# Attention phase: per-head sums of squares moved to the scalar engine's accumulator, and the value-state decay rewritten to touch only each head's own blocks

A Trainium2 kernel in raw Bass, reviewed for correctness before it was run.

## The reference

~~~python
import numpy as np
import jax
import jax.numpy as jnp
def _softmax(x, axis=-1):
    return jax.nn.softmax(x, axis=axis)
def _gelu(x):
    return jax.nn.gelu(x, approximate=True)
def _silu(x):
    return jax.nn.silu(x)
def _sigmoid(x):
    return jax.nn.sigmoid(x)
def _layernorm(x, axis=-1, eps=1e-05):
    m = jnp.mean(x, axis=axis, keepdims=True)
    v = jnp.var(x, axis=axis, keepdims=True)
    return (x - m) / jnp.sqrt(v + eps)
def _scatter_add(tgt, idx, src, axis=0):
    return tgt.at[idx].add(src)
def _segment_sum(src, seg, n):
    return jax.ops.segment_sum(src, seg, n)
kernel_name = 'mk_macaron_d1_jaxref_r4_484ca6'
def setup_inputs(seed: int=0):
    np.random.seed(seed)
    _w = jnp.asarray
    def _L0_attn_setup():
        import jax, jax.numpy as jnp
        import numpy as np
        B, T, D = (4, 512, 256)
        H = 4
        K = D // H
        V = D // H
        M = 64
        GATE_LOGIT_NORMALIZER = 8.0
        NORM_EPS = 1e-05
        def _swish(x):
            return x * jax.nn.sigmoid(x)
        def _gsa_recurrence(q, k, v, s, g, scale):
            b, t, h, dk = q.shape
            dv = v.shape[-1]
            m = s.shape[-1]
            def step(carry, inp):
                hk, hv = carry
                q_t, k_t, v_t, s_t, g_t = inp
                ge = jnp.exp(g_t)
                hk = hk * ge[:, :, None, :] + k_t[..., :, None] * s_t[..., None, :]
                logits = jnp.einsum('bhk,bhkm->bhm', q_t * scale, hk)
                p = jax.nn.softmax(logits, axis=-1)
                hv = hv * ge[..., :, None] + s_t[..., :, None] * v_t[..., None, :]
                o_t = jnp.einsum('bhm,bhmv->bhv', p, hv)
                return ((hk, hv), o_t)
            init = (jnp.zeros((b, h, dk, m), q.dtype), jnp.zeros((b, h, m, dv), q.dtype))
            xs = tuple((jnp.moveaxis(a, 1, 0) for a in (q, k, v, s, g)))
            _, o = jax.lax.scan(step, init, xs)
            return jnp.moveaxis(o, 0, 1)
        key = jax.random.key(seed)
        ks = jax.random.split(key, 6)
        sc = lambda n: 1.0 / np.sqrt(n)
        return {'x': jax.random.normal(ks[0], (B, T, D), jnp.float32), 'Wq': jax.random.normal(ks[1], (D, H * K), jnp.float32) * sc(D), 'Wk': jax.random.normal(ks[2], (D, H * K), jnp.float32) * sc(D), 'Wv': jax.random.normal(ks[3], (D, H * V), jnp.float32) * sc(D), 'Wf': jax.random.normal(ks[4], (D, H * M), jnp.float32) * sc(D), 'g_norm_w': jnp.ones((V,), jnp.float32), 'Wo': jax.random.normal(ks[5], (H * V, D), jnp.float32) * sc(H * V)}
    _L0_attn_in = _L0_attn_setup()
    def _L0_ffn_setup():
        import jax, jax.numpy as jnp
        import numpy as np
        D_MODEL, D_FF, D2, DL = (256, 1024, 64, 64)
        D1 = D_FF // D2
        BATCH, SEQ = (2, 256)
        KERNEL_SCALE = D2 ** 0.5
        key = jax.random.key(seed)
        ks = jax.random.split(key, 7)
        xav = lambda k, shape, fan: jax.random.normal(k, shape, jnp.float32) * (2.0 / sum(fan)) ** 0.5
        x = jax.random.normal(ks[0], (BATCH, SEQ, D_MODEL), jnp.float32)
        m1 = xav(ks[1], (D_MODEL, DL), (D_MODEL, DL))
        m2 = xav(ks[2], (DL, D1, D2), (DL, D_FF))
        mb = jax.random.normal(ks[3], (D1, D2), jnp.float32)
        w1 = xav(ks[4], (D_MODEL, D1, D2), (D_MODEL, D_FF))
        w2 = xav(ks[5], (D2, D1, D_MODEL), (D_FF, D_MODEL)) * KERNEL_SCALE
        b2 = jax.random.normal(ks[6], (D_MODEL,), jnp.float32)
        return {'x': x, 'm1': m1, 'm2': m2, 'mb': mb, 'w1': w1, 'w2': w2, 'b2': b2}
    _L0_ffn_in = _L0_ffn_setup()
    _d = {'L0_attn_x': _L0_attn_in['x'], 'L0_attn_Wq': _L0_attn_in['Wq'], 'L0_attn_Wk': _L0_attn_in['Wk'], 'L0_attn_Wv': _L0_attn_in['Wv'], 'L0_attn_Wf': _L0_attn_in['Wf'], 'L0_attn_g_norm_w': _L0_attn_in['g_norm_w'], 'L0_attn_Wo': _L0_attn_in['Wo'], 'L0_ffn_m1': _L0_ffn_in['m1'], 'L0_ffn_m2': _L0_ffn_in['m2'], 'L0_ffn_mb': _L0_ffn_in['mb'], 'L0_ffn_w1': _L0_ffn_in['w1'], 'L0_ffn_w2': _L0_ffn_in['w2'], 'L0_ffn_b2': _L0_ffn_in['b2']}
    _x0 = _d['L0_attn_x']
    _d['L0_attn_x'] = jax.random.normal(jax.random.fold_in(jax.random.key(seed), 1), (32, 512, 256), dtype=_x0.dtype)
    del _x0
    return _d
def reference(L0_attn_x, L0_attn_Wq, L0_attn_Wk, L0_attn_Wv, L0_attn_Wf, L0_attn_g_norm_w, L0_attn_Wo, L0_ffn_m1, L0_ffn_m2, L0_ffn_mb, L0_ffn_w1, L0_ffn_w2, L0_ffn_b2):
    def _L0_attn_ref(x, Wq, Wk, Wv, Wf, g_norm_w, Wo):
        import jax, jax.numpy as jnp
        import numpy as np
        B, T, D = (4, 512, 256)
        H = 4
        K = D // H
        V = D // H
        M = 64
        GATE_LOGIT_NORMALIZER = 8.0
        NORM_EPS = 1e-05
        def _swish(x):
            return x * jax.nn.sigmoid(x)
        def _gsa_recurrence(q, k, v, s, g, scale):
            b, t, h, dk = q.shape
            dv = v.shape[-1]
            m = s.shape[-1]
            def step(carry, inp):
                hk, hv = carry
                q_t, k_t, v_t, s_t, g_t = inp
                ge = jnp.exp(g_t)
                hk = hk * ge[:, :, None, :] + k_t[..., :, None] * s_t[..., None, :]
                logits = jnp.einsum('bhk,bhkm->bhm', q_t * scale, hk)
                p = jax.nn.softmax(logits, axis=-1)
                hv = hv * ge[..., :, None] + s_t[..., :, None] * v_t[..., None, :]
                o_t = jnp.einsum('bhm,bhmv->bhv', p, hv)
                return ((hk, hv), o_t)
            init = (jnp.zeros((b, h, dk, m), q.dtype), jnp.zeros((b, h, m, dv), q.dtype))
            xs = tuple((jnp.moveaxis(a, 1, 0) for a in (q, k, v, s, g)))
            _, o = jax.lax.scan(step, init, xs)
            return jnp.moveaxis(o, 0, 1)
        b, t, d = x.shape
        q = _swish((x @ Wq).reshape(b, t, H, K))
        k = _swish((x @ Wk).reshape(b, t, H, K))
        v = (x @ Wv).reshape(b, t, H, V)
        f = jax.nn.log_sigmoid((x @ Wf).reshape(b, t, H, M)) / GATE_LOGIT_NORMALIZER
        s = 1.0 - jnp.exp(f)
        o = _gsa_recurrence(q, k, v, s, f, scale=K ** (-0.5))
        o = o * jax.lax.rsqrt(jnp.mean(o * o, axis=-1, keepdims=True) + NORM_EPS) * g_norm_w
        return o.reshape(b, t, H * V) @ Wo
    def _L0_ffn_ref(x, m1, m2, mb, w1, w2, b2):
        import jax, jax.numpy as jnp
        import numpy as np
        D_MODEL, D_FF, D2, DL = (256, 1024, 64, 64)
        D1 = D_FF // D2
        BATCH, SEQ = (2, 256)
        KERNEL_SCALE = D2 ** 0.5
        x_shape = x.shape
        xf = x.reshape(-1, x_shape[-1])
        d1 = w1.shape[1]
        lr = xf @ m1
        mask_logits = jnp.einsum('bl,lxy->bxy', lr, m2) + mb
        quant_mask = jnp.argmax(mask_logits, axis=-1)
        w1p = jnp.transpose(w1, (1, 2, 0))
        w2p = jnp.transpose(w2, (1, 0, 2))
        j = jnp.arange(d1)[None, :]
        w = w1p[j, quant_mask]
        mid = jnp.einsum('ai,aji->aj', xf, w)
        relu = jax.nn.relu(mid)
        v = w2p[j, quant_mask]
        res = jnp.einsum('ai,aij->aj', relu, v) + b2
        return res.reshape(x_shape)
    x = L0_attn_x
    x = x + 0.5 * _L0_ffn_ref(_layernorm(x, axis=-1), L0_ffn_m1, L0_ffn_m2, L0_ffn_mb, L0_ffn_w1, L0_ffn_w2, L0_ffn_b2)
    x = x + _L0_attn_ref(_layernorm(x, axis=-1), L0_attn_Wq, L0_attn_Wk, L0_attn_Wv, L0_attn_Wf, L0_attn_g_norm_w, L0_attn_Wo)
    x = x + 0.5 * _L0_ffn_ref(_layernorm(x, axis=-1), L0_ffn_m1, L0_ffn_m2, L0_ffn_mb, L0_ffn_w1, L0_ffn_w2, L0_ffn_b2)
    return x
_drawn_inputs = setup_inputs
def setup_inputs(seed=0):
    import zlib
    import numpy as np
    out = dict(_drawn_inputs(seed))
    spreads = {'L0_attn_g_norm_w': (1.0, 0.2)}
    factors = {'L0_attn_Wq': 8.0, 'L0_attn_Wk': 8.0}
    for name, (base, spread) in spreads.items():
        noise = np.random.default_rng([zlib.crc32(name.encode()), seed]).standard_normal(out[name].shape)
        drawn = base * np.exp(spread * noise) if base else spread * noise
        out[name] = jnp.asarray(drawn.astype(out[name].dtype))
    for name, factor in factors.items():
        out[name] = (out[name] * factor).astype(out[name].dtype)
    return out
~~~

## The kernel before

This version passed the check below.

Parts that the change does not touch are left out, as marked.

~~~python
from contextlib import ExitStack
import concourse.bass as bass
from concourse import mybir
P = 128
BLOCK = 32
class Tile:
    def __init__(self, n0, base, tiles, i=None, unroll=2):
        self.n = n0 if i is None else i * unroll + n0
        self.row = self.n - base
        self.slot = n0 % 2
        self.half = n0 // 2 if i is None else i * (unroll // 2) + n0 // 2
        self.ring = n0 % 4
        self.chunk = (n0 - base) % 4
        self.quarter = n0 // 4 if i is None else i * (unroll // 4) + n0 // 4
        self.seq = (n0 - base) // 4 if i is None else i * (unroll // 4) + (n0 - base) // 4
        self.last = base + tiles
    def has(self, lag):
        return not isinstance(self.n, int) or 0 <= self.n - lag < self.last
def after(eng, sem, tile, lag=0):
    if tile.has(lag):
        eng.wait_ge(sem, tile.n + (1 - lag))
def after_dma(eng, sems, tile, lag=0):
# ... lines 23 to 62 left out
def build(nc, a, out, tiles, d_model, d_ff, d2, d_low, heads):
    f32, f16, bf16 = mybir.dt.float32, mybir.dt.float16, mybir.dt.bfloat16
    ALU = mybir.AluOpType
    ACT = mybir.ActivationFunctionType
    AX = mybir.AxisListType
    KD = d_model // P
    KF = d_ff // P
    GROUPS = d_ff // d2
    BANK = 512
    EPS = 1e-5
    S_LOW = 64.0
    S_UP = 64.0
    S_DOWN = 16.0
    FFN_SCALE = 0.5 / (S_UP * S_DOWN)
    FLOOR = -3.0e38
    FAR_BELOW = -(2.0 ** 40)
    S_ATT = 64.0
    HD = d_model // heads
    PAIRS = d_model // P
    CHUNKS = 4
    GATE = 1.0 / 8.0
    QK_SCALE = float(HD) ** -0.5
    MIDDLE = P // 2
    ctx = ExitStack()
    with ctx:
        def sb(name, shape, dt=f32):
            return ctx.enter_context(nc.sbuf_tensor(name, shape, dt))
        def sem(name):
            return ctx.enter_context(nc.semaphore(name))
# ... lines 92 to 95 left out
        banks = ctx.enter_context(nc.psum_tensor("banks", [P, 8 * BANK], f32))
# ... lines 97 to 140 left out
        MASKS = 5 + P // HD
        masks_zeroed, masks_made, wo_scaled = sem("masks_zeroed"), sem("masks_made"), sem("wo_scaled")
        class Norm:
# ... lines 144 to 175 left out
            def centre(self, pool, t):
                after(pool, self.moments_made, t)
                nc.gpsimd.tensor_tensor(self.var_eps[:, t.slot], self.moments[:, t.slot, 1:2], eps_col[:, 0:1],
                                        ALU.add).then_inc(self.var_eps_made, 1)
                after(pool, self.var_eps_made, t)
                nc.gpsimd.tensor_tensor(self.rstd[:, t.slot], self.var_eps[:, t.slot], minus_half[:, 0:1],
# ... lines 182 to 212 left out
        with ExitStack() as staging:
            def st(name, shape, dt=f32):
                return staging.enter_context(nc.sbuf_tensor(name, shape, dt))
# ... lines 216 to 262 left out
            def make_ffn_consts(pool):
# ... lines 264 to 274 left out
                nc.gpsimd.memset(eps_col[:, :], EPS).then_inc(norm_consts_set, 1)
                nc.gpsimd.memset(eps_sum_col[:, :], EPS * HD).then_inc(norm_consts_set, 1)
                nc.gpsimd.memset(restart[:, :], 0.0).then_inc(ident_zeroed, 1)
                pool.wait_ge(ident_zeroed, 1)
                nc.gpsimd.memset(restart[:, 0:d_ff:d2], FLOOR).then_inc(ident_made, 1)
                pool.wait_ge(norm_consts_set, 3)
            def make_attention_consts(pool):
# ... lines 282 to 295 left out
                pool.wait_ge(masks_made, 4)
                nc.gpsimd.tensor_scalar(ramp16[:, :], tri_f[:, :], GATE, None, ALU.mult).then_inc(masks_made, 1)
                nc.gpsimd.memset(own_head[:, :], 0.0).then_inc(masks_zeroed, 1)
                pool.wait_ge(masks_zeroed, 4)
                for h in range(P // HD):
# ... lines 301 to 328 left out
            def rest_of_low_rank_in(dve):
                dve.wait_ge(highs_made, 1)
                for k in range(KD):
                    last = nc.vector.scalar_tensor_tensor(twice(m1_hl[:, 1])[:, k],
                                                          m1_f[:, k].broadcast_to([P, 2, d_low]), S_LOW,
                                                          twice(m1_hl[:, 0])[:, k], ALU.mult, ALU.subtract)
                last.then_inc(lows_made, 1)
            def first_parts_of_bias(dve):
                dve.wait_ge(loaded["mb"], 16)
                nc.vector.tensor_scalar(mb_parts[:, 0], mb_f[:, :], S_LOW, None, ALU.mult).then_inc(mb_chain, 1)
                dve.wait_ge(mb_chain, 1)
                nc.vector.scalar_tensor_tensor(mb_rest[:, 0], mb_f[:, :], S_LOW, mb_parts[:, 0],
                                               ALU.mult, ALU.subtract).then_inc(mb_chain, 1)
            def rest_of_low_rank_out(dve):
                dve.wait_ge(mb_chain, 2)
# ... lines 344 to 352 left out
            def rest_of_up(dve):
                dve.wait_ge(highs_made, 3)
                nc.vector.scalar_tensor_tensor(w1_hl[:, 1], w1_f[:, :, :], S_UP, w1_hl[:, 0],
                                               ALU.mult, ALU.subtract).then_inc(lows_made, 1)
            def rest_of_down(dve):
                dve.wait_ge(highs_made, 4)
                nc.vector.scalar_tensor_tensor(w2_hl[:, 1], w2_f[:, :, :], S_DOWN, w2_hl[:, 0],
                                               ALU.mult, ALU.subtract).then_inc(lows_made, 1)
            def scale_out_weights(dve):
                dve.wait_ge(loaded["wo"], 16 * KD)
                dve.wait_ge(loaded["g"], 16 * KD)
                nc.vector.tensor_tensor(wo_f[:, :, :], wo_f[:, :, :], g_f[:, :, :].broadcast_to([P, KD, d_model]),
                                        ALU.mult).then_inc(wo_scaled, 1)
            def rest_of_attention(dve):
                dve.wait_ge(highs_made, 6)
                nc.vector.scalar_tensor_tensor(wqkfv_hl[:, 1],
                                               wqkfv_f[:, :, :, :].rearrange("p k n d -> p k (n d)"), S_ATT,
                                               wqkfv_hl[:, 0], ALU.mult, ALU.subtract).then_inc(lows_made, 1)
                dve.wait_ge(highs_made, 7)
                nc.vector.scalar_tensor_tensor(wo_hl[:, 1], wo_f[:, :, :], S_ATT, wo_hl[:, 0],
                                               ALU.mult, ALU.subtract).then_inc(lows_made, 1)
        def three(dst, left, right, blocks):
            last = None
# ... lines 376 to 385 left out
        def ffn_phase(src, dst, base, starts_at, low_ps, res_ps, projected=None):
            src_t = src.rearrange("(t p) d -> t p d", p=P)
            dst_t = dst.rearrange("(t p) d -> t p d", p=P)
            UNROLL, LONGEST_LAG = (4 if projected is not None else 8), 4
            D = d_model
            PER_BANK = BANK // P
# ... lines 392 to 436 left out
            def on_gpsimd(pool):
                def add_bias(t):
# ... lines 439 to 441 left out
                    nc.gpsimd.tensor_tensor(x_res[:, t.slot], x_res[:, t.slot], half_b2[:, :],
                                            ALU.add).then_inc(res_biased, 1)
                stages = [(add_bias, -1), (lambda t: norm.low(pool, t), 3), (lambda t: norm.centre(pool, t), 5)]
                def gate_low(t):
# ... lines 446 to 505 left out
            def on_vector(dve):
                groups = runmax[:, :].rearrange("p (g d) -> p g d", g=GROUPS)
                def first_max(t):
# ... lines 509 to 512 left out
                    nc.vector.tensor_tensor_scan(runmax[:, :], restart[:, :], logits_ps[:, :], FLOOR,
                                                 ALU.add, ALU.max).then_inc(runmax_made, 1)
                def reached(t):
                    after(dve, runmax_made, t)
# ... lines 517 to 535 left out
                def finish(t):
# ... lines 537 to 541 left out
                    nc.vector.scalar_tensor_tensor(x_out[:, t.slot],
                                                   res_ps, FFN_SCALE,
                                                   x_res[:, t.slot], ALU.mult, ALU.add).then_inc(out_made, 1)
                def blocks_of_x1(t):
                    after(dve, norm.stats_made, t, lag=-8)
# ... lines 547 to 568 left out
            def on_tensor(pe):
                def mask_logits(t):
# ... lines 571 to 581 left out
                    for c in range(2):
# ... lines 583 to 585 left out
                        last = nc.tensor.matmul(logits_ps[:, cols], low_h1[:, t.slot], m2_low_mb[:, cols],
                                                start=False, stop=True)
                    last.then_inc(logits_done, 1)
                def up(t):
                    if is_first(t) and in_first:
# ... lines 591 to 607 left out
                def pick(t):
# ... lines 609 to 611 left out
                    for c in range(KF):
                        cols = slice(c * P, (c + 1) * P)
                        last = nc.tensor.matmul(mid_ps[t.slot][:, cols], unpicked[:, t.slot, cols],
                                                far_ident[:, :], start=False, stop=True,
                                                skip_group_check=True)
                    last.then_inc(mid_picked, 1)
                def low_rank(t):
                    if is_first(t) and in_first:
# ... lines 620 to 631 left out
                def down(t):
# ... lines 633 to 635 left out
                    elif is_first(t):
                        pe.wait_ge(S["o_raw_made"], tiles)
                        pe.wait_ge(S["att_res_added"], tiles)
                    after(pe, mid_low_made, t)
# ... lines 640 to 670 left out
        def attention_phase(src, projected, dst, starts_at):
# ... lines 672 to 674 left out
            D = d_model
# ... lines 676 to 715 left out
            res_loaded, x_res, x_out = pair("att_res_loaded"), att_x_res, att_x_out
            def heads_of(ap):
                return ap.rearrange("p (h m) -> p h m", h=heads)
            def pairs_of(ap):
# ... lines 720 to 722 left out
            LATER = range(1, CHUNKS)
            EARLIER = range(0, CHUNKS - 1)
# ... lines 725 to 733 left out
            def on_sync(sp):
# ... lines 735 to 751 left out
                def move_o(t):
                    after(sp, S["o_turned"], t)
                    for b in range(P // BLOCK):
                        rows = slice(b * BLOCK, (b + 1) * BLOCK)
                        sp.dma_start(oT_32[:, t.slot, :, rows], o_blocks[rows, t.slot]).then_inc(o_moved[t.slot], 16)
                def begin():
# ... lines 758 to 762 left out
                def finish_stores():
                    for s in range(2):
                        sp.wait_ge(att_stored[s], 16 * tiles // 2)
                return Phase([(load_residual, -4), (load_qkv, 2), (load_gates, 4), (load_mixed, 4), (store, -5),
                              (move_o, -3)],
                             tiles, base, UNROLL, LONGEST_LAG, starts_at, begin, finish_stores)
            def on_gpsimd(pool):
                def is_first(t):
                    return isinstance(t.n, int) and t.n == 0
                def own_decay(t):
                    if t.chunk:
                        after_chunk(pool, S["decay_rows_made"], t, LATER)
                        after_chunk(pool, S["Hk_made"], t, LATER, lag=4)
                        nc.gpsimd.tensor_tensor(
                            pairs_of(decay_own[:, t.ring]), pairs_of(decay_rows[:, t.ring]),
                            own_head[:, :].rearrange("p (a c) -> p a c", a=1).broadcast_to([P, PAIRS, P]),
                            ALU.mult).then_inc(S["decay_own_made"], 1)
                def weight(t):
                    after(pool, S["prob_made"], t)
                    after(pool, S["PtT_done"], t, lag=2)
                    nc.gpsimd.tensor_tensor(Pt[:, t.slot], prob[:, t.slot], expG[:, t.ring],
                                            ALU.mult).then_inc(S["Pt_made"], 1)
                def rms(t):
                    after(pool, S["o_sum_made"], t)
                    nc.gpsimd.tensor_tensor(o_sum_eps[:, t.slot], o_sum[:, t.slot],
                                            eps_sum_col[:, :].broadcast_to([P, heads]),
                                            ALU.add).then_inc(S["o_sum_eps_made"], 1)
                    after(pool, S["o_sum_eps_made"], t)
                    nc.gpsimd.tensor_tensor(o_rms[:, t.slot], o_sum_eps[:, t.slot],
                                            minus_half[:, :].broadcast_to([P, heads]),
                                            ALU.pow).then_inc(S["o_rms_made"], 1)
                    after(pool, S["o_rms_made"], t)
                    after(pool, S["o_turned"], t, lag=2)
                    nc.gpsimd.tensor_tensor(heads_of(o_norm[:, t.slot]), heads_of(o_raw[:, t.slot]),
                                            per_head(o_rms[:, t.slot]), ALU.mult).then_inc(S["o_norm_made"], 1)
                def o_low(t):
                    after(pool, S["o_high_made"], t)
                    nc.gpsimd.tensor_tensor(oT[:, t.slot, 1], oT_32[:, t.slot], oT[:, t.slot, 0], ALU.subtract
                                            ).then_inc(S["o_low_made"], 1)
                return Phase([(rms, -2), (weight, 0), (own_decay, 2), (o_low, -4)],
                             tiles, base, UNROLL, LONGEST_LAG, starts_at)
            def on_scalar(act):
                def exp_sums(t):
# ... lines 806 to 809 left out
                    after(act, S["Pt_made"], t, lag=4)
                    nc.scalar.activation(expG[:, t.ring], G_ps, ACT.Exp).then_inc(S["expG_made"], 1)
                    if t.chunk:
                        after_chunk(act, S["decay_own_made"], t, LATER, lag=4)
                        nc.scalar.activation(decay_rows[:, t.ring], decay_ps, ACT.Exp
                                             ).then_inc(S["decay_rows_made"], 1)
                        after_chunk(act, S["decay_col_done"], t, LATER)
                        after_chunk(act, S["Hv_made"], t, LATER, lag=4)
                        nc.scalar.activation(decay_col[:, t.ring], col_ps, ACT.Exp
                                             ).then_inc(S["decay_col_made"], 1)
                def evacuate_T(t):
                    after(act, S["T_done"], t)
                    after(act, S["B_done"], t, lag=4)
                    nc.scalar.activation(kT_StT[:, t.ring],
                                         bank_T[:, :].rearrange("p (n a t) -> p n a t", n=2, a=PAIRS),
                                         ACT.Copy).then_inc(S["T_made"], 1)
                def softmax_exp(t):
                    after(act, S["minus_top_made"], t)
                    after(act, S["Pt_made"], t, lag=2)
                    after(act, S["inv_total_made"], t, lag=2)
                    for h in range(heads):
                        cols = slice(h * HD, (h + 1) * HD)
                        last = nc.scalar.activation(prob[:, t.slot, cols], logit[:, t.slot, cols], ACT.Exp,
                                                    bias=minus_top[:, t.slot, h:h + 1],
                                                    accum_out=total[:, t.slot, h:h + 1])
                    last.then_inc(S["prob_made"], 1)
                def evacuate_PtT(t):
                    after(act, S["PtT_done"], t)
                    after(act, S["o_done"], t, lag=2)
                    nc.scalar.activation(PtT[:, t.slot], pairs_of(PtT_ps), ACT.Copy).then_inc(S["PtT_made"], 1)
                def square(t):
                    after(act, S["o_raw_made"], t)
                    after(act, S["o_sum_made"], t, lag=2)
                    nc.scalar.activation(o_sq[:, t.slot], o_raw[:, t.slot], ACT.Square
                                         ).then_inc(S["o_sq_made"], 1)
                def o_high(t):
                    after_moves(act, o_moved, t)
                    after(act, S["proj_done"], t, lag=2)
                    nc.scalar.activation(oT[:, t.slot, 0], oT_32[:, t.slot], ACT.Copy
                                         ).then_inc(S["o_high_made"], 1)
                return Phase([(evacuate_PtT, -1), (evacuate_T, 1), (square, -2),
                               (softmax_exp, 0), (o_high, -4), (exp_sums, 2)],
                             tiles, base, UNROLL, LONGEST_LAG, starts_at)
            def on_vector(dve):
                def make_St(t):
                    after(dve, S["expnG_made"], t)
                    after_ring_dma(dve, gates_loaded, t)
                    after(dve, S["o_done"], t, lag=4)
                    nc.vector.scalar_tensor_tensor(St[:, t.ring], gates[:, t.ring, 1], 1.0, expnG[:, t.slot],
                                                   ALU.subtract, ALU.mult, reverse0=True
                                                   ).then_inc(S["St_made"], 1)
                def mask_AB(t):
                    if isinstance(t.n, int) and t.n == 0:
                        dve.wait_ge(masks_made, MASKS)
                    has_A, has_B = t.has(0), t.has(2)
                    which = slice(0 if has_A else 1, 2 if has_B else 1)
                    count = which.stop - which.start
                    after(dve, S["A_done"], t)
                    after(dve, S["B_done"], t, lag=2)
                    after(dve, S["L_done"], t, lag=2)
                    after(dve, S["o_done"], t, lag=4)
                    nc.vector.tensor_tensor(
                        masked[:, t.slot, :, which].rearrange("p z b (a t) -> p z (b a) t", a=PAIRS),
                        pair_ps[:, :, which].rearrange("p z b (a t) -> p z (b a) t", a=PAIRS),
                        causal[:, :].rearrange("p (z b t) -> p z b t", z=1, b=1
                                               ).broadcast_to([P, 2, count * PAIRS, P]),
                        ALU.mult).then_inc(S["AB_masked"], 1)
                def scale_logits(t):
                    after(dve, S["L_done"], t)
                    after(dve, S["expG_made"], t)
                    after(dve, S["prob_made"], t, lag=2)
                    nc.vector.scalar_tensor_tensor(logit[:, t.slot], L_ps, QK_SCALE,
                                                   expG[:, t.ring], ALU.mult, ALU.mult
                                                   ).then_inc(S["logit_made"], 1)
                    after(dve, S["logit_made"], t)
                    nc.vector.tensor_reduce(minus_top[:, t.slot], heads_of(logit[:, t.slot]), AX.X, ALU.max,
                                            negate=True).then_inc(S["minus_top_made"], 1)
                def invert_totals(t):
                    after(dve, S["prob_made"], t)
                    nc.vector.reciprocal(inv_total[:, t.slot], total[:, t.slot]
                                         ).then_inc(S["inv_total_made"], 1)
                def add_states(t):
                    if t.chunk == CHUNKS - 1:
                        return
                    after_chunk(dve, S["update_done"], t, EARLIER)
                    update = bank_state[:, :].rearrange("p (n a c) -> p n a c", n=2, a=PAIRS)
                    if t.chunk:
                        after_chunk(dve, S["Hk_made"], t, LATER)
                        after_chunk(dve, S["Hv_made"], t, LATER)
                        nc.vector.tensor_tensor(state_sum[:, :, :, :], state[:, t.slot], update, ALU.add
                                                ).then_inc(S["state_sum_made"], 1)
                    else:
                        nc.vector.tensor_copy(state_sum[:, :, :, :], update).then_inc(S["state_sum_made"], 1)
                def decay_Hk(t):
                    if t.chunk:
                        after_chunk(dve, S["decay_own_made"], t, LATER)
                        after_chunk(dve, S["state_sum_made"], t, EARLIER, lag=1)
                        after(dve, S["L_done"], t, lag=2)
                        nc.vector.tensor_tensor(state[:, t.slot, 0], state_sum[:, 0],
                                                pairs_of(decay_own[:, t.ring]), ALU.mult
                                                ).then_inc(S["Hk_made"], 1)
                def decay_Hv(t):
                    if t.chunk:
                        after_chunk(dve, S["decay_col_made"], t, LATER)
                        after_chunk(dve, S["state_sum_made"], t, EARLIER, lag=1)
                        after(dve, S["o_done"], t, lag=2)
                        for a in range(PAIRS):
                            last = nc.vector.scalar_tensor_tensor(
                                state[:, t.slot, 1, a], state_sum[:, 1, a], decay_col[:, t.ring, a:a + 1],
                                own_head[:, :], ALU.mult, ALU.mult)
                        last.then_inc(S["Hv_made"], 1)
                def divide_o(t):
                    after(dve, S["o_done"], t)
                    after(dve, S["inv_total_made"], t)
                    after(dve, S["o_norm_made"], t, lag=2)
                    nc.vector.tensor_tensor(heads_of(o_raw[:, t.slot]), heads_of(o_ps),
                                            per_head(inv_total[:, t.slot]), ALU.mult
                                            ).then_inc(S["o_raw_made"], 1)
                def sum_squares(t):
                    after(dve, S["o_sq_made"], t)
                    nc.vector.tensor_reduce(o_sum[:, t.slot], heads_of(o_sq[:, t.slot]), AX.X, ALU.add
                                            ).then_inc(S["o_sum_made"], 1)
                def turn_o(t):
                    after(dve, S["o_norm_made"], t)
                    after(dve, S["o_low_made"], t, lag=2)
                    nc.vector.transpose(o_blocks[:, t.slot], o_norm[:, t.slot]).then_inc(S["o_turned"], 1)
                def finish(t):
                    after(dve, S["proj_done"], t)
                    after_dma(dve, res_loaded, t)
                    after_dma(dve, att_stored, t, lag=2)
                    nc.vector.scalar_tensor_tensor(x_out[:, t.slot], out_ps, HD ** 0.5 / S_ATT,
                                                   x_res[:, t.slot], ALU.mult, ALU.add
                                                   ).then_inc(S["att_res_added"], 1)
                return Phase([(divide_o, -2), (decay_Hv, 0), (sum_squares, -2), (scale_logits, 0),
                               (mask_AB, 1, 2), (finish, -5), (add_states, 0), (decay_Hk, 1), (turn_o, -3),
                               (invert_totals, 0), (make_St, 2)],
                             tiles, base, UNROLL, LONGEST_LAG, starts_at)
            def on_tensor(pe):
                def is_first(t):
                    return isinstance(t.n, int) and t.n == 0
                def transpose_kSt(t):
                    if is_first(t):
                        pe.wait_ge(runmax_made, tiles)
                    after_ring_dma(pe, qkv_loaded, t)
                    after(pe, S["St_made"], t)
                    after(pe, S["T_made"], t, lag=1)
                    for n, rows in enumerate((qkv[:, t.ring, 1], St[:, t.ring])):
                        for a in range(PAIRS):
                            at = (n * PAIRS + a) * P
                            last = nc.tensor.transpose(bank_T[:, at:at + P], rows[:, a * P:(a + 1) * P],
                                                       ident32[:, :])
                    last.then_inc(S["T_done"], 1)
                def head_products(which, left, right, done):
                    for z in range(2):
                        rows = slice(z * HD, (z + 1) * HD)
                        for a in range(PAIRS):
                            last = nc.tensor.matmul(pair_ps[:, z, which, a * P:(a + 1) * P],
                                                    left(rows, a), right(rows, a), start=True, stop=True)
                    last.then_inc(done, 1)
                def products_A(t):
                    if is_first(t):
                        pe.wait_ge(mid_low_made, tiles)
                    after(pe, S["T_made"], t)
                    after(pe, S["AB_masked"], t, lag=1)
# ... lines 974 to 980 left out
                def with_state(t, dst, left, which, made, inner, right, done):
                    after_chunk(pe, made, t, LATER)
                    for a in range(PAIRS):
                        if t.chunk:
                            nc.tensor.matmul(dst[:, a * P:(a + 1) * P], left[:, a],
                                             state[:, t.slot, which, a], start=True, stop=True)
                        for z in range(2):
                            at = a * P + z * HD
                            last = nc.tensor.matmul(dst[:, at:at + HD], inner[:, z, a * P:(a + 1) * P],
                                                    right[:, at:at + HD], start=(t.chunk == 0),
                                                    stop=True,
                                                    skip_group_check=True)
                    last.then_inc(done, 1)
                def logits(t):
                    after(pe, S["AB_masked"], t)
# ... lines 996 to 999 left out
                def read_out(t):
                    if is_first(t):
                        pe.wait_ge(swish_made, tiles)
                    pe.wait_ge(S["AB_masked"], t.n + 3)
                    after(pe, S["o_raw_made"], t, lag=1)
                    after(pe, S["att_res_added"], t, lag=4)
                    with_state(t, o_ps, PtT[:, t.slot], 1, S["Hv_made"], masked[:, t.slot, :, 1],
                               qkv[:, t.ring, 2], S["o_done"])
                def update_states(t):
                    if t.chunk < CHUNKS - 1:
                        after_last_chunk(pe, S["state_sum_made"], t, EARLIER, lag=1)
                        k, v = qkv[:, t.ring, 1], qkv[:, t.ring, 2]
                        for n, (left, right) in enumerate(((k, St[:, t.ring]), (St[:, t.ring], v))):
                            for a in range(PAIRS):
                                cols = slice(a * P, (a + 1) * P)
                                at = (n * PAIRS + a) * P
                                last = nc.tensor.matmul(bank_state[:, at:at + P], left[:, cols], right[:, cols],
                                                        start=True, stop=True)
                        last.then_inc(S["update_done"], 1)
                def log_gate_sums(t):
                    if is_first(t):
# ... lines 1021 to 1026 left out
                    for part in range(2):
                        last = nc.tensor.matmul(G_ps, ramp16[:, :], now[:, part],
                                                start=(part == 0), stop=(part == 1))
                    if t.chunk:
                        after_ring_dma(pe, mixed_loaded, t)
                        between = halves_of(mixed[:, t.ring])
                        for part in range(2):
                            last = nc.tensor.matmul(decay_ps, ones16[:, :], between[:, part],
                                                    start=(part == 0), stop=(part == 1))
                    last.then_inc(S["G_done"], 1)
                    if t.chunk:
                        after(pe, S["logit_made"], t, lag=2)
                        after_last_chunk(pe, S["decay_col_made"], t, LATER, lag=1)
                        for a in range(PAIRS):
                            for part in range(2):
                                last = nc.tensor.matmul(col_ps[:, a:a + 1],
                                                        between[:, part, a * P:(a + 1) * P], ones16[:, 0:1],
                                                        start=(part == 0), stop=(part == 1))
                        last.then_inc(S["decay_col_done"], 1)
                def project_out(t):
                    if is_first(t):
                        pe.wait_ge(highs_made, 7)
                        pe.wait_ge(lows_made, 6)
                    after(pe, S["o_low_made"], t)
                    after(pe, S["o_raw_made"], t, lag=-3)
                    after(pe, S["att_res_added"], t, lag=1)
                    three(out_ps, lambda p, k: oT[:, t.slot, p, k], lambda p, k: wo_hl[:, p, k],
                          KD).then_inc(S["proj_done"], 1)
                def transpose_Pt(t):
                    after(pe, S["Pt_made"], t)
                    after(pe, S["PtT_made"], t, lag=1)
                    for a in range(PAIRS):
                        last = nc.tensor.transpose(PtT_ps[:, a * P:(a + 1) * P], Pt[:, t.slot, a * P:(a + 1) * P],
                                                   ident32[:, :])
                    last.then_inc(S["PtT_done"], 1)
                return Phase([(transpose_kSt, 1), (logits, 0), (products_A, 1),
                              (products_B, -1), (project_out, -5), (update_states, 0), (log_gate_sums, 2),
                              (read_out, -1), (transpose_Pt, 0)],
                             tiles, base, UNROLL, LONGEST_LAG, starts_at)
            return on_sync, on_gpsimd, on_scalar, on_vector, on_tensor
        res_loaded, out_stored, att_stored = pair("res_loaded"), pair("out_stored"), pair("att_stored")
        qk_projected, vf_projected = sem("qk_projected"), sem("vf_projected")
        swish_made, vf_scaled = sem("swish_made"), sem("vf_scaled")
        qkvf_stored, qkvf_ps = pair("qkvf_stored"), bank(7)
        gates_stored = four("gates_stored")
        def halves_of(gates):
            return gates[:, 0].bitcast(f16).rearrange("p (n d) -> p n d", n=2)
        S = {n: sem(n) for n in (
            "gate_abs", "gate_exp", "gate_ln", "gate_logsig", "gate_high", "gate_low",
            "G_done", "expG_made", "expnG_made", "decay_rows_made", "decay_own_made",
            "decay_col_done", "decay_col_made", "St_made", "T_done", "T_made",
            "A_done", "B_done", "AB_masked", "L_done", "logit_made", "minus_top_made", "prob_made",
            "inv_total_made", "Pt_made", "PtT_done", "PtT_made",
            "update_done", "state_sum_made", "Hk_made", "Hv_made",
            "o_done", "o_raw_made", "o_sq_made", "o_sum_made", "o_sum_eps_made", "o_rms_made",
            "o_norm_made", "o_turned", "o_high_made", "o_low_made",
            "proj_done", "att_res_added")}
        low_done, low_high_made = sem("low_done"), sem("low_high_made")
        low_h1_made, low_low_made = sem("low_h1_made"), sem("low_low_made")
        logits_done, runmax_made, step_made = sem("logits_done"), sem("runmax_made"), sem("step_made")
        unpicked_made, mid_picked = sem("unpicked_made"), sem("mid_picked")
        mid_high_made, mid_low_made = sem("mid_high_made"), sem("mid_low_made")
        res_done, res_biased, out_made = sem("res_done"), sem("res_biased"), sem("out_made")
        x1 = nc.dram_tensor("x1", [tiles * P, d_model], f32, kind="Internal").ap()
        x2 = nc.dram_tensor("x2", [tiles * P, d_model], f32, kind="Internal").ap()
        projected = nc.dram_tensor("projected", [tiles, P, 3, d_model], f32, kind="Internal").ap()
        gates_d = nc.dram_tensor("gates_d", [tiles * P, 2, d_model], f32, kind="Internal").ap()
        gates_by_tile = gates_d.rearrange("(t p) n d -> t p n d", p=P)
        ATTENTION_AT = tiles + 3
        SECOND_AT = ATTENTION_AT + tiles + 3
        sync_1, gpsimd_1, scalar_1, vector_1, tensor_1 = ffn_phase(
            a["x"], x1, 0, 0, bank(0)[:, d_model:d_model + P], bank(0)[:, 0:d_model], projected)
        sync_2, gpsimd_2, scalar_2, vector_2, tensor_2 = attention_phase(x1, projected, x2, ATTENTION_AT)
        sync_3, gpsimd_3, scalar_3, vector_3, tensor_3 = ffn_phase(
            x2, out, tiles, SECOND_AT, bank(0)[:, 0:P], bank(7)[:, 0:d_model])
        with nc.Block() as block:
            @block.sync
            def _(sp):
                flow(sp, sync_1(sp), sync_2(sp), sync_3(sp))
            @block.gpsimd
            def _(pool):
                flow(pool, gpsimd_1(pool), gpsimd_2(pool), gpsimd_3(pool))
            @block.scalar
            def _(act):
                flow(act, scalar_1(act), scalar_2(act), scalar_3(act))
# ... lines 1112 to 1117 left out
INPUTS = {
# ... lines 1119 to 1122 left out
def kernel(**inputs):
# ... lines 1124 to 1129 left out
    for short, name in INPUTS.items():
# ... lines 1131 to 1135 left out
        a[short] = nc.dram_tensor(f"in_{name}", arr.shape, _mybir.dt.from_np(arr.dtype), kind="ExternalInput").ap()
    tokens, d_model = arrays["in_L0_attn_x"].shape
    d_low, groups, d2 = arrays["in_L0_ffn_m2"].shape
    heads = d_model // arrays["in_L0_attn_g_norm_w"].shape[0]
    out = nc.dram_tensor("out", (tokens, d_model), _mybir.dt.float32, kind="ExternalOutput").ap()
    build(nc, a, out, tokens // P, d_model, groups * d2, d2, d_low, heads)
    r = _run(nc, [arrays], core_ids=[0])
    return r.results[0]["out"].reshape(shape)
~~~

## The change

The change takes work off the vector engine in the attention phase. The sum of squares for the output RMS norm now comes from the `accum_out` of four per-head `Square` activations, so the vector reduction and the `o_sq_made` semaphore go away. `decay_Hv` no longer multiplies by the `own_head` mask. It scales only the diagonal head blocks with two `tensor_tensor` instructions, and relies on a one-time `memset` to keep the off-diagonal blocks of the value state at zero.

~~~diff
--- before.py
+++ after.py
@@ -836,19 +836,22 @@
                 def evacuate_PtT(t):
                     after(act, S["PtT_done"], t)
                     after(act, S["o_done"], t, lag=2)
                     nc.scalar.activation(PtT[:, t.slot], pairs_of(PtT_ps), ACT.Copy).then_inc(S["PtT_made"], 1)
-                def square(t):
+                def square_sums(t):
                     after(act, S["o_raw_made"], t)
-                    after(act, S["o_sum_made"], t, lag=2)
-                    nc.scalar.activation(o_sq[:, t.slot], o_raw[:, t.slot], ACT.Square
-                                         ).then_inc(S["o_sq_made"], 1)
+                    after(act, S["o_sum_eps_made"], t, lag=2)
+                    for h in range(heads):
+                        cols = slice(h * HD, (h + 1) * HD)
+                        last = nc.scalar.activation(o_sq[:, t.slot, cols], o_raw[:, t.slot, cols], ACT.Square,
+                                                    accum_out=o_sum[:, t.slot, h:h + 1])
+                    last.then_inc(S["o_sum_made"], 1)
                 def o_high(t):
                     after_moves(act, o_moved, t)
                     after(act, S["proj_done"], t, lag=2)
                     nc.scalar.activation(oT[:, t.slot, 0], oT_32[:, t.slot], ACT.Copy
                                          ).then_inc(S["o_high_made"], 1)
-                return Phase([(evacuate_PtT, -1), (evacuate_T, 1), (square, -2),
+                return Phase([(evacuate_PtT, -1), (evacuate_T, 1), (square_sums, -2),
                                (softmax_exp, 0), (o_high, -4), (exp_sums, 2)],
                              tiles, base, UNROLL, LONGEST_LAG, starts_at)
             def on_vector(dve):
                 def make_St(t):
@@ -912,24 +915,24 @@
                     if t.chunk:
                         after_chunk(dve, S["decay_col_made"], t, LATER)
                         after_chunk(dve, S["state_sum_made"], t, EARLIER, lag=1)
                         after(dve, S["o_done"], t, lag=2)
-                        for a in range(PAIRS):
-                            last = nc.vector.scalar_tensor_tensor(
-                                state[:, t.slot, 1, a], state_sum[:, 1, a], decay_col[:, t.ring, a:a + 1],
-                                own_head[:, :], ALU.mult, ALU.mult)
+                        for z in range(2):
+                            own = slice(z * HD, (z + 1) * HD)
+                            last = nc.vector.tensor_tensor(
+                                state[own, t.slot, 1, :, own], state_sum[own, 1, :, own],
+                                decay_col[own, t.ring].rearrange("p (a c) -> p a c", c=1).broadcast_to([HD, PAIRS, HD]),
+                                ALU.mult)
                         last.then_inc(S["Hv_made"], 1)
                 def divide_o(t):
+                    if isinstance(t.n, int) and t.n == 0:
+                        nc.vector.memset(state[:, :, 1], 0.0)
                     after(dve, S["o_done"], t)
                     after(dve, S["inv_total_made"], t)
                     after(dve, S["o_norm_made"], t, lag=2)
                     nc.vector.tensor_tensor(heads_of(o_raw[:, t.slot]), heads_of(o_ps),
                                             per_head(inv_total[:, t.slot]), ALU.mult
                                             ).then_inc(S["o_raw_made"], 1)
-                def sum_squares(t):
-                    after(dve, S["o_sq_made"], t)
-                    nc.vector.tensor_reduce(o_sum[:, t.slot], heads_of(o_sq[:, t.slot]), AX.X, ALU.add
-                                            ).then_inc(S["o_sum_made"], 1)
                 def turn_o(t):
                     after(dve, S["o_norm_made"], t)
                     after(dve, S["o_low_made"], t, lag=2)
                     nc.vector.transpose(o_blocks[:, t.slot], o_norm[:, t.slot]).then_inc(S["o_turned"], 1)
@@ -939,9 +942,9 @@
                     after_dma(dve, att_stored, t, lag=2)
                     nc.vector.scalar_tensor_tensor(x_out[:, t.slot], out_ps, HD ** 0.5 / S_ATT,
                                                    x_res[:, t.slot], ALU.mult, ALU.add
                                                    ).then_inc(S["att_res_added"], 1)
-                return Phase([(divide_o, -2), (decay_Hv, 0), (sum_squares, -2), (scale_logits, 0),
+                return Phase([(divide_o, -2), (decay_Hv, 0), (scale_logits, 0),
                                (mask_AB, 1, 2), (finish, -5), (add_states, 0), (decay_Hk, 1), (turn_o, -3),
                                (invert_totals, 0), (make_St, 2)],
                              tiles, base, UNROLL, LONGEST_LAG, starts_at)
             def on_tensor(pe):
@@ -1077,9 +1080,9 @@
             "decay_col_done", "decay_col_made", "St_made", "T_done", "T_made",
             "A_done", "B_done", "AB_masked", "L_done", "logit_made", "minus_top_made", "prob_made",
             "inv_total_made", "Pt_made", "PtT_done", "PtT_made",
             "update_done", "state_sum_made", "Hk_made", "Hv_made",
-            "o_done", "o_raw_made", "o_sq_made", "o_sum_made", "o_sum_eps_made", "o_rms_made",
+            "o_done", "o_raw_made", "o_sum_made", "o_sum_eps_made", "o_rms_made",
             "o_norm_made", "o_turned", "o_high_made", "o_low_made",
             "proj_done", "att_res_added")}
         low_done, low_high_made = sem("low_done"), sem("low_high_made")
         low_h1_made, low_low_made = sem("low_h1_made"), sem("low_low_made")
~~~

## The check

The check is the build for the chip, then a run in the instruction-level simulator with its race detector on. The run must end, and the outputs must be finite and agree with the reference within bounds. The ways it can end:

A. it passes
B. a data race: two accesses to the same memory (SBUF, PSUM or DRAM) that nothing orders, a PSUM bank conflict among them
C. a semaphore race: a wait that different increments can meet, or an increment or clear that is not ordered with a wait and can change what the wait sees
D. deadlock or hang: instructions wait on each other for ever, whether the build finds the cycle, the simulator stops, or the run times out
E. NaN or inf turns up in an output or on the way
F. wrong values: finite, but they differ from the reference by more than the check allows
G. a read of memory that was never written or still holds another tile's data, or an access out of bounds
H. the build refuses the kernel: no space, an operand or instruction that the hardware rules do not allow, or a check of the builder such as low-precision accumulation
I. the chip stops the program with an error

## The review, before the run

**Sum of squares.** `square_sums` waits `o_raw_made` for tile t, written by `divide_o`.
- Reuse of `o_sum` is covered by `after(act, S["o_sum_eps_made"], t, lag=2)`, because gpsimd's `o_sum_eps` add is its only reader.
- That wait also orders the rewrite of `o_sq`, which nothing reads now: last activation, `o_sum_made`, pool, `o_sum_eps_made`, ACT.
- `accum_out` with one increment on the last head follows `softmax_exp`, which already passed and does not zero `total`.
- There is one `o_sum_made` increment per tile, as before. No wait on `o_sq_made` remains in the shown code.
- `divide_o` rewrites `o_raw` after `o_norm_made` lag 2, which follows `o_sum_made` and so the ACT read.
- No cycle: `rms` needs `square_sums` of the same tile, which needs `divide_o` of that tile and `o_sum_eps_made` of two tiles earlier.

**Orderings lost with `sum_squares`.** DVE no longer waits on ACT there. `scale_logits` still waits on its own `logit_made` every step. That covers the chunk-0 `tensor_copy` into `state_sum` against the previous `decay_Hv` read. `invert_totals` is still ordered after `divide_o`, since ACT runs `square_sums(t-2)` before `softmax_exp(t)`.

**New `decay_Hv` operands.** Output and both inputs start at partition 0 or 64 together. The `[64, PAIRS]` column broadcasts to `[64, PAIRS, 64]`. The maths matches the masked form provided the off-diagonal blocks are zero. The increment on the z=1 instruction follows the same `last` idiom as before.

**The memset: least trusted.** It stands in `divide_o` under `t.n == 0`. `divide_o` is listed first, but its offset is -2. The offsets mean tile = step + offset: `products_A` +1, `products_B` -1 and `mask_AB` +1 with B at lag 2 agree only that way. So `divide_o(0)`, and the memset, run at step 2.

Vector order with real numbers:
- Step 0: `add_states(0)` copies the update, then `decay_Hk(1)` runs.
- Step 1: `decay_Hv(1)` (chunk 1, slot 1) writes only the diagonal blocks of `state[:, 1, 1]`. Then `add_states(1)` reads `state[:, t.slot]` whole, off-diagonal 64×64 blocks included.
- Step 2: `memset(state[:, :, 1], 0.0)`, `divide_o(0)`, then `decay_Hv(2)` on slot 0.

At step 1 nothing in the shown code has written those off-diagonal blocks. The old version wrote all 128 columns through `own_head`, so it needed no initialisation. Memory never written holds NaN. If the buffer reuses freed staging bytes, it holds old weights instead. Any NaN lands in off-diagonal `state_sum` blocks that `decay_Hv` no longer reads, so it need not reach the output, but the read itself is illegitimate.

Two further faults follow at step 2:
- The memset clears slot 1 after `decay_Hv(1)` filled it. PE's `read_out(1)` has Hv_made but also waits `o_raw_made` for tile 0, incremented after the memset. It therefore reads zeros, and tile 1 loses its carried value state. The first tokens of that tile depend on it most, so finite errors would appear.
- The memset has no increment. The next writer of slot 0, `decay_Hv(2)`, waits `decay_col_made(2)`, `state_sum_made(1)` and `o_done(0)`, none of which follows the memset. This is a same-engine write after write without a semaphore. The setup code does wait in that case: `pool.wait_ge(ident_zeroed, 1)` between the two memsets of `restart`. The detector may report it if the run gets that far.

The memset against earlier accesses is ordered: `add_states(1)` waits `Hv_made(1)`, and `decay_Hk(2)` waits `state_sum_made(1)` at step 1.

The earliest event is the step-1 read of unwritten state. The uncertainty is how it surfaces and whether `state` lies over staging bytes. The memset belongs before `decay_Hv(1)`, with a semaphore.

Chances: A 4%, B 25%, C 1%, D 2%, E 20%, F 17%, G 29%, H 2%, I 0%.

Forecast: G

## The result

The version read memory that it had not written, or went out of bounds.

~~~text
RuntimeError: Attempt to read data for sbuf tensor state (id: 89) accessed memory that's partially uninitialized
~~~

## The repair

A later version passed the same check. Against the failing version:

~~~diff
--- before.py
+++ after.py
@@ -906,32 +906,32 @@
                 def decay_Hk(t):
                     if t.chunk:
                         after_chunk(dve, S["decay_own_made"], t, LATER)
                         after_chunk(dve, S["state_sum_made"], t, EARLIER, lag=1)
                         after(dve, S["L_done"], t, lag=2)
                         nc.vector.tensor_tensor(state[:, t.slot, 0], state_sum[:, 0],
                                                 pairs_of(decay_own[:, t.ring]), ALU.mult
                                                 ).then_inc(S["Hk_made"], 1)
                 def decay_Hv(t):
+                    if isinstance(t.n, int) and t.n == 0:
+                        nc.vector.memset(state[:, :, 1], 0.0)
                     if t.chunk:
                         after_chunk(dve, S["decay_col_made"], t, LATER)
                         after_chunk(dve, S["state_sum_made"], t, EARLIER, lag=1)
                         after(dve, S["o_done"], t, lag=2)
                         for z in range(2):
                             own = slice(z * HD, (z + 1) * HD)
                             last = nc.vector.tensor_tensor(
                                 state[own, t.slot, 1, :, own], state_sum[own, 1, :, own],
                                 decay_col[own, t.ring].rearrange("p (a c) -> p a c", c=1).broadcast_to([HD, PAIRS, HD]),
                                 ALU.mult)
                         last.then_inc(S["Hv_made"], 1)
                 def divide_o(t):
-                    if isinstance(t.n, int) and t.n == 0:
-                        nc.vector.memset(state[:, :, 1], 0.0)
                     after(dve, S["o_done"], t)
                     after(dve, S["inv_total_made"], t)
                     after(dve, S["o_norm_made"], t, lag=2)
                     nc.vector.tensor_tensor(heads_of(o_raw[:, t.slot]), heads_of(o_ps),
                                             per_head(inv_total[:, t.slot]), ALU.mult
                                             ).then_inc(S["o_raw_made"], 1)
                 def turn_o(t):
                     after(dve, S["o_norm_made"], t)
                     after(dve, S["o_low_made"], t, lag=2)
~~~

## Which parts matter

Each of these was run through the same check:

- only the part of the repair at lines 915 to 915 (from `if t.chunk:`) of the failing version: failed with a data race ("RaceCondition: Single-core race (core 0) / WRITE(state) without proper synchronization with prior op WRITE(state) which is DVE instruction #1701, but this WRITE is only synchronized with DVE instructions through #1696. / Prior Instruction I-5674 : DVE Memset out=[dt.float32@state_set+256:[[1024, 128], [512, 2], [1, 256]]] mode=Const constant=0 ")
- only the part of the repair at lines 927 to 928 (from `if isinstance(t.n, int) and t.n == 0:`) of the failing version: read memory that it had not written, or went out of bounds, as before

## Why

`decay_Hv` used to write every column of a value state, using `own_head` to put zeros in the blocks that belong to another head. The new form writes only `state[own, t.slot, 1, :, own]`, the diagonal 64x64 blocks. The off-diagonal blocks therefore need zeros from elsewhere, and `nc.vector.memset(state[:, :, 1], 0.0)` is meant to supply them. The fault is where that memset stands: in `divide_o`, under `t.n == 0`.

`divide_o` comes first in the vector engine's list, but as `(divide_o, -2)`. The offsets are consistent with tile = step + offset; `flow` and `Phase` are left out, so this is read from the list. The order is then:

- Step 0: `add_states(0)` takes the `tensor_copy` branch and does not read `state`. `decay_Hk(1)` fills `state[:, 1, 0]` whole.
- Step 1: `decay_Hv(1)` writes only the diagonal blocks of `state[:, 1, 1]`. `add_states(1)` has chunk 1 and reads `state[:, t.slot]`, that is slot 1, both halves and all columns.
- Step 2: `divide_o(0)` runs the memset.

At step 1 half 0 is written, and half 1 only on its diagonal. That matches "partially uninitialized" for `state`. The message names no instruction. The other reader of half 1, `read_out(1)`, waits for `o_raw_made` of tile 0, which is incremented after the memset. This leaves `add_states(1)` as the reader.

The repair moves the memset to `decay_Hv`, whose offset is 0. It now runs at step 0, before any read or write of half 1. It needs no semaphore of its own. `decay_Hv(1)` waits for `state_sum_made` of tile 0, and `add_states(0)` raises that after the memset in vector order. Later trips write only diagonal blocks, so the zeros stay in both slots. This cures the fault: the zeros are now there before the first read.

The part runs show that both halves of the move are needed.

- **Early memset added, late one kept:** the unwritten read is gone and a race appears. The prior write is a memset on `+256:[[1024, 128], [512, 2], [1, 256]]`, half 1 of both slots. Both memsets have that output. The early one is ordered as above and passes in the full repair, so the late one is meant. The next writer in code order is `decay_Hv(2)`. It waits for `decay_col_made(2)`, `state_sum_made(1)` and `o_done(0)`, and none of these follows the late memset. The exact instruction numbers were not counted out.
- **Late memset only removed:** the unwritten read remains, so the late memset never served that read.

The late memset has a further consequence by reading, not run. It clears slot 1 after `decay_Hv(1)` filled it and before `read_out(1)` may read it, so tile 1 would lose its carried value state. No run reached an output comparison with the late memset in place.

`square_sums`, the removal of `sum_squares` and `o_sq_made`, and the arithmetic of the new `decay_Hv` stay as they were in the version that passed. They have no part in the failure.

## On a chip

By the code, the stale off-diagonal values that `add_states(1)` reads would only land in `state_sum` blocks that `decay_Hv` no longer uses, so that read alone would do no harm. The misplaced memset would do harm: it zeroes slot 1 before `read_out(1)` uses it, so tile 1 would come out without its carried value state. This rests on the code alone and was not run on a chip.

## The review in hindsight

The review was right. The deciding step was to turn the offsets into step numbers: "So `divide_o(0)`, and the memset, run at step 2", set against `add_states(1)` reading the whole slot at step 1. From that came "At step 1 nothing in the shown code has written those off-diagonal blocks", which matches the tool's message.

Its second point, that `decay_Hv(2)` waits for nothing that follows the memset, matches the race in the run that kept the late memset.

Its cure asks for more than the repair needed: "The memset belongs before `decay_Hv(1)`, with a semaphore." The repaired version passes without a new semaphore. The line `after_chunk(dve, S["state_sum_made"], t, EARLIER, lag=1)` already puts `decay_Hv(1)` behind a vector instruction that comes after the early memset. The review had itself listed that kind of wait for tile 2.

## What to carry to other kernels

When a masked write of a whole buffer becomes a write of only its useful blocks, find every reader that still takes the whole buffer, and the write that now covers the rest. In a software-pipelined schedule, place a one-time initialisation by its stage's offset first, and by its place in the list within a step: tile 0 of a stage with offset -2 runs two steps after tile 0 of a stage with offset 0. Then check that the next writer and the first readers wait on something that follows the initialisation. Here the early memset was covered by an existing semaphore, and the late one raced.
